# four-layer graph network with layer normalisation over 128 graphs

A Trainium2 kernel in raw Bass, and a series of changes to it. Each change is traced through the code, then its result is given.

The kernel keeps the node features `x` of 128 graphs on chip and runs four graph layers, each in its own `nc.Block()`, or in two for layer 2, in which the engines run separate instruction streams. A setup block loads weights, features and the first adjacency groups, prepares `wac` and the node mask, and fills `bn6` with per-graph statistics through `stats`. Layers 1 to 3 mostly walk 16 pairs of groups of four graphs: the tensor engine multiplies into PSUM banks, the scalar and vector engines evacuate them, and the results are added into `x` or stored. `layernorm_scales` and `layernorm_std` turn `bn6` into the scale and bias of the next layer. Within a block, order between engines, DMA queues and dependent steps of one engine comes from counted semaphores such as `s_w`, `s_bn`, `s_p1` and `s_c1`.

## The inputs

The reference program's inputs, by name, type and shape:

~~~text
x: float32 [128, 128, 64]
adj: float32 [128, 128, 128]
nodemask: float32 [128, 128]
L0_gnn_W1: float32 [128, 192]
L0_gnn_b1: float32 [192]
L0_gnn_W2: float32 [192, 64]
L0_gnn_b2: float32 [64]
L1_gnn_W0: float32 [64, 128]
L1_gnn_b0: float32 [128]
L1_gnn_W1: float32 [128, 128]
L1_gnn_b1: float32 [128]
L1_gnn_W2: float32 [128, 128]
L1_gnn_b2: float32 [128]
L1_gnn_Wout: float32 [128, 64]
L1_gnn_bout: float32 [64]
L2_gnn_weight: float32 [64, 64]
L2_gnn_bias: float32 [64]
L2_gnn_gamma: float32 [64]
L2_gnn_beta: float32 [64]
L3_gnn_t: float32 []
L3_gnn_W1: float32 [128, 64]
L3_gnn_b1: float32 [64]
L3_gnn_W2: float32 [64, 64]
L3_gnn_b2: float32 [64]
L3_gnn_E1: float32 [128, 64]
L3_gnn_be1: float32 [64]
L3_gnn_E2: float32 [64, 1]
L3_gnn_be2: float32 [1]
~~~

## The kernel

This version passes the check below. Parts that the changes do not touch are left out, as marked.

~~~python
import concourse.bass as bass
from concourse import mybir
from contextlib import ExitStack
F32 = mybir.dt.float32
F16 = mybir.dt.float16
I32 = mybir.dt.int32
ALU = mybir.AluOpType
ACT = mybir.ActivationFunctionType
AX = mybir.AxisListType
def gnn_stack_kernel(nc, a, out):
    B, N, F = a["x"].shape
    H = a["L0_gnn_W2"].shape[0]
    D1 = a["L1_gnn_W0"].shape[1]
    GS = 4
    NG = B // GS
    NI = NG // 2
    BANKS = [(0, 0, 2), (1, 2, 2), (5, 4, 2), (6, 6, 1)]
    SC = 7
    MAXC = -(-N // SC)
    DIV, SH = 9363, 16
    EPS = 1e-5
    KEY = 257.0
    XC = 512
    NXC = B * F // XC
    GX = XC // F
    ctx = ExitStack()
    with ctx:
        def sb(name, shape, dt=F32):
            return ctx.enter_context(nc.sbuf_tensor(name, shape, dt))
        def sem(name):
            return ctx.enter_context(nc.semaphore(name))
# ... lines 32 to 63 left out
        l3w2 = sb("l3w2", [F + 1, F])
        nm_in = sb("nm_in", [B, N])
        nm = sb("nm", [N, B])
        rcnt = sb("rcnt", [N, 1])
        cnt_col = sb("cnt_col", [N, 1])
# ... lines 69 to 95 left out
        hn = sb("hn", [N, 2, (GS + 1) * F])
        hT = hT0
        msg = adj_in
        hid = acc[:, 0:2, 0:GS * N]
        upd = acc[:, 2:4, 0:GS * F]
        ss = sb("ss", [N, B])
        tmp = rs[:, :, :, :, :].rearrange("p u q t j -> p (u q t j)")[:, 0:8 * XC].bitcast(F32)\
            .rearrange("p (a c) -> p a c", c=XC)
        stat = sb("stat", [N, 6, F])
        bank = [ctx.enter_context(nc.psum_tensor(f"bank{n}", [N, 512], F32)) for n in range(8)]
        adj_v = a["adj"].rearrange("b i j -> i b j")
        x_v = a["x"].rearrange("b n f -> n b f")
        out_v = out.rearrange("b n f -> n b f")
        x3 = x[:, :].rearrange("p (b f) -> p b f", f=F)
        ds = bass.ds
        s_w = sem("weights_loaded")
        s_x = [sem(f"x_loaded{n}") for n in range(4)]
        s_adj = [sem(f"adj_loaded{p}") for p in range(2)]
        s_const = sem("constants_made")
        s_pstep = sem("pool_setup_step")
        s_vstep = sem("vector_setup_step")
        s_wmax = sem("weight_max_ready")
        s_wall = sem("weight_max_spread")
        s_nmT = sem("nodemask_transposed")
        s_nm = sem("nodemask_copied")
        s_cnt = sem("nodemask_counted")
        s_bn = sem("layernorm_stats_made")
        s_lnstep = sem("layernorm_step")
        s_var64 = sem("variances_ready")
        s_std = sem("std_ready")
        s_rstd = sem("rstd_ready")
        s_ln = sem("layernorm_scales_ready")
        def row(ap, n):
            return ap.rearrange("(a n) -> a n", a=1)
        def spread(ap, n):
            return ap.unsqueeze(0).broadcast_to([N, n])
        loads = [
            (w1a[:, :], a["L0_gnn_W1"][0:F, :]), (w1b[:, :], a["L0_gnn_W1"][F:2 * F, :]),
            (wac[F:F + 1, 0:H], row(a["L0_gnn_b1"], H)),
            (w2a[:, :], a["L0_gnn_W2"][0:N, :]), (w2b[0:H - N, :], a["L0_gnn_W2"][N:H, :]),
            (w2b[H - N:H - N + 1, :], row(a["L0_gnn_b2"], F)),
            (l1w0[0:F, :], a["L1_gnn_W0"]), (l1w0[F:F + 1, :], row(a["L1_gnn_b0"], D1)),
            (l1w1[:, :], a["L1_gnn_W1"]), (l1w2[:, :], a["L1_gnn_W2"]), (l1wo[:, :], a["L1_gnn_Wout"]),
            (l1b1[:, :], spread(a["L1_gnn_b1"], D1)), (l1b2[:, :], spread(a["L1_gnn_b2"], D1)),
            (l1bo[:, :], spread(a["L1_gnn_bout"], F)),
            (l2w[0:F, :], a["L2_gnn_weight"]), (l2w[F:F + 1, :], row(a["L2_gnn_bias"], F)),
            (gamma[:, :], spread(a["L2_gnn_gamma"], F)), (beta[:, :], spread(a["L2_gnn_beta"], F)),
            (l3w1[:, :], a["L3_gnn_W1"]), (l3b1[:, :], a["L3_gnn_b1"].rearrange("(n a) -> n a", a=1)),
            (l3w2[0:F, :], a["L3_gnn_W2"]), (l3w2[F:F + 1, :], row(a["L3_gnn_b2"], F)),
            (nm_in[:, :], a["nodemask"]),
        ]
        ALL_W = 16 * len(loads)
        def load_adj(eng, g, p):
            eng.dma_start(adj_in[:, p, :].rearrange("i (b j) -> i b j", j=N), adj_v[:, ds(GS * g, GS), :])\
               .then_inc(s_adj[p], 16)
        def layernorm_std(act, n):
            act.wait_ge(s_var64, n)
            nc.scalar.activation(std[:, :], var[:, :], ACT.Sqrt, bias=eps_col[:, 0:1], scale=1.0 / F)\
              .then_inc(s_std, 1)
        def layernorm_scales(dve, n):
            v = nc.vector
            m0, q0, m1, q1 = (bn6[:, :, k] for k in (1, 2, 4, 5))
            v.tensor_tensor(msum[:, :], m0, m1, ALU.add)
            v.tensor_tensor(dif[:, :], m0, m1, ALU.subtract)
            v.tensor_tensor(var[:, :], q0, q1, ALU.add).then_inc(s_lnstep, 1)
            dve.wait_ge(s_lnstep, 2 * n - 1)
            v.scalar_tensor_tensor(out=dif[:, :], in0=dif[:, :], scalar=F / 4.0, in1=dif[:, :],
                                   op0=ALU.mult, op1=ALU.mult).then_inc(s_lnstep, 1)
            dve.wait_ge(s_lnstep, 2 * n)
            v.tensor_tensor(var[:, :], var[:, :], dif[:, :], ALU.add).then_inc(s_var64, 1)
            dve.wait_ge(s_std, n)
            v.reciprocal(rstd[:, :], std[:, :]).then_inc(s_rstd, 1)
            dve.wait_ge(s_rstd, n)
            v.scalar_tensor_tensor(out=nmr[:, :], in0=msum[:, :], scalar=-0.5, in1=rstd[:, :],
                                   op0=ALU.mult, op1=ALU.mult).then_inc(s_ln, 1)
        def stats(b):
            return nc.vector.bn_stats(bn6[:, ds(b, 1), :].rearrange("p a t -> p (a t)"), x[:, ds(b * F, F)])
        with nc.Block() as block:
            @block.sync
            def _(sp):
                load_adj(sp, 0, 0)
                for n in range(4):
                    sp.dma_start(x3[:, 32 * n:32 * n + 32, :], x_v[:, 32 * n:32 * n + 32, :]).then_inc(s_x[n], 16)
                load_adj(sp, 1, 1)
            @block.gpsimd
            def _(pool):
                g = nc.gpsimd
                g.memset(ident[:, :], 0.0)
                g.memset(ident16[:, :], 0.0)
                g.memset(rankw[:, :], 1.0).then_inc(s_pstep, 1)
                pool.wait_ge(s_pstep, 1)
                for m in (ident, ident16):
                    g.affine_select(out=m[:, :], in_=m[:, :], compare_op=ALU.not_equal, fill=1.0,
                                    base=0, pattern=[[-1, N]], channel_multiplier=1)
                g.affine_select(out=rankw[:, :], in_=rankw[:, :], compare_op=ALU.is_ge, fill=0.0,
                                base=0, pattern=[[1, N]], channel_multiplier=-1).then_inc(s_pstep, 1)
                pool.wait_ge(s_pstep, 2)
                g.affine_select(out=rankw[:, :], in_=rankw[:, :], compare_op=ALU.not_equal, fill=KEY,
                                base=0, pattern=[[-1, N]], channel_multiplier=1)
                g.memset(ones16[:, :], 1.0)
                g.memset(ones[:, :], 1.0)
                g.memset(eps_col[:, :], EPS)
                g.memset(hn[:, :, 0:F], 0.0)
                g.iota(key_i[:, :], pattern=[[SC, MAXC + 1]], base=int(KEY), channel_multiplier=0)\
                 .then_inc(s_const, 1)
                pool.wait_ge(s_wmax, 1)
                g.partition_all_reduce(wmax_all[:, :], wmax[:, :], N, bass.bass_isa.ReduceOp.max)\
                 .then_inc(s_wall, 1)
            @block.scalar
            def _(act):
                for dst, src in loads:
                    act.dma_start(dst, src).then_inc(s_w, 16)
                act.wait_ge(s_const, 1)
                layernorm_std(act, 1)
            @block.tensor
            def _(pe):
                pe.wait_ge(s_const, 1)
                pe.wait_ge(s_w, ALL_W)
                nc.tensor.transpose(bank[0][:, 0:N], nm_in[:, :], ident[:, :]).then_inc(s_nmT, 1)
                pe.wait_ge(s_nm, 1)
                nc.tensor.matmul(bank[1][:, 0:B], ones[:, :], nm[:, :], start=True, stop=True).then_inc(s_cnt, 1)
            @block.vector
            def _(dve):
                v = nc.vector
                steps = [0]
                def settled(ins):
                    steps[0] += 1
                    ins.then_inc(s_vstep, 1)
                    dve.wait_ge(s_vstep, steps[0])
                v.memset(wmax[:, :], 0.0)
                v.memset(hT0[F:F + 1, :, :], 1.0)
                v.memset(wac[F:F + 1, H:2 * H], 0.0)
                dve.wait_ge(s_w, ALL_W)
                settled(v.tensor_tensor(wac[0:F, 0:H], w1a[:, :], w1b[:, :], ALU.add))
                v.tensor_copy(wac[0:F, H:2 * H], w1b[:, :])
                settled(v.tensor_scalar(wac[:, 0:H], wac[:, 0:H], -1.0, None, ALU.mult))
                v.tensor_reduce(wmax[0:F + 1, :], wac[:, :], AX.X, ALU.max, apply_absolute_value=True)\
                 .then_inc(s_wmax, 1)
                dve.wait_ge(s_nmT, 1)
                v.tensor_copy(nm[:, :], bank[0][:, 0:B]).then_inc(s_nm, 1)
                dve.wait_ge(s_cnt, 1)
                settled(v.tensor_reduce(cnt_col[:, :], bank[1][:, 0:B], AX.X, ALU.add))
                v.reciprocal(rcnt[:, :], cnt_col[:, :])
                dve.wait_ge(s_wall, 1)
                settled(v.tensor_scalar(wmax_all[:, :], wmax_all[:, :], 2.0 ** -60, None, ALU.max))
                settled(v.tensor_scalar(wexp[:, :].bitcast(I32), wmax_all[:, :].bitcast(I32), 0x7F800000, None,
                                        ALU.bitwise_and))
                v.tensor_scalar(unscale[:, :], wexp[:, :], -(2.0 ** -8), None, ALU.mult)
                settled(v.reciprocal(wscale[:, :], wexp[:, :]))
                settled(v.tensor_scalar(wscale[:, :], wscale[:, :], 2.0 ** 8, None, ALU.mult))
                settled(v.tensor_scalar(wac[:, :], wac[:, :], wscale[0:F + 1, :], None, ALU.mult))
                dve.wait_ge(s_const, 1)
                v.tensor_copy(slot_key[:, :], key_i[:, :])
                for n in range(4):
                    dve.wait_ge(s_x[n], 16)
                    with dve.Fori(0, 4) as j:
                        for e in range(8):
                            last = stats(32 * n + 8 * j + e)
                        last.then_inc(s_bn, 1)
                dve.wait_ge(s_bn, 16)
                layernorm_scales(dve, 1)
        s_adjTp = sem("adj_transposed")
        s_sg = sem("sign_made")
        s_mask = sem("mask_made")
        s_rank = sem("ranks_made")
        s_rs = sem("ranks_copied")
        s_deg = sem("degree_row_copied")
        s_nop = sem("slot_count_step")
        s_n = sem("slot_counts_ready")
        s_np = sem("padding_counted")
        s_npad = sem("padding_copied")
        s_h = sem("h_normalised")
        s_hTp = sem("h_transposed")
        s_hT = sem("h_transpose_copied")
        s_AC = sem("AC_product_made")
# ... lines 271 to 274 left out
        s_done = [sem(f"edges_in_bank{k}") for k, _, _ in BANKS]
        s_free = [sem(f"bank{k}_summed") for k, _, _ in BANKS]
        s_half = sem("neighbour_sums_paired")
        s_hm = sem("neighbour_sum_ready")
# ... lines 279 to 282 left out
        s_bn0 = sem("layer1_stats_made")
        pT, pU = bank[2][:, 0:2 * N], bank[7][:, 0:F]
        pA3, pDeg, pH, pAC, pPad = bank[3], bank[4], bank[4], bank[2], bank[4]
        def known(v):
            return isinstance(v, int)
        def pe_adj(pe, g, p, use):
            pe.wait_ge(s_adj[p], use * 16 + 16)
# ... lines 290 to 313 left out
        def pe_ac(pe, b, g, p, q):
            pe.wait_ge(s_hT, g + 1)
            pe.wait_ge(s_hi, b)
            if not (known(b) and b < 4):
                pe.wait_ge(s_hmT, b - 3)
            nc.tensor.matmul(pAC[:, 0:2 * H], hT0[:, p, q * N:(q + 1) * N], wac[:, :], start=True, stop=True)\
              .then_inc(s_AC, 1)
        def pe_transpose_sum(pe, b, par):
            pe.wait_ge(s_hm, b + 1)
            if not (known(b) and b + 4 > B):
                pe.wait_ge(s_hi, b + 4)
            else:
# ... lines 326 to 334 left out
        def pe_chunk(pe, q, c, cnt, prev):
            pe.reg_mov(prev, cnt)
            pe.reg_add(cnt, cnt, 1)
            for k, (n_bank, first, slots) in enumerate(BANKS):
                ps = bank[n_bank]
                pe.wait_ge(s_free[k], prev)
# ... lines 341 to 366 left out
        def all_iterations(eng, body):
            around(0, body)
            with eng.Fori(1, NI - 1) as i:
                around(i, body)
            around(NI - 1, body)
# ... lines 372 to 396 left out
        def act_pad(act, g, p):
            act.wait_ge(s_np, g + 1)
            nc.scalar.activation(neg_pad[:, p, :], pPad[:, 0:GS], ACT.Copy, scale=0.25).then_inc(s_npad, 1)
# ... lines 400 to 424 left out
        def dve_counts(dve, g):
# ... lines 426 to 431 left out
            dve.wait_ge(s_nop, 4 * g + 2)
            nc.vector.tensor_scalar(maxdeg_i[:, :], maxdeg[:, :], float(DIV), None, ALU.mult).then_inc(s_nop, 1)
            dve.wait_ge(s_nop, 4 * g + 3)
            nc.vector.tensor_scalar(chunks[:, ds(g * GS, GS)], maxdeg_i[:, :], SH, None, ALU.arith_shift_right)\
# ... lines 436 to 441 left out
        def dve_onehot(p, q, c):
            nc.vector.tensor_scalar(onehot[:, ds(c * (SC * N), SC * N)],
                                    rs[:, p, q, :, :].rearrange("p t j -> p (t j)"),
                                    slot_key[:, ds(c, 1)], None, ALU.is_equal).then_inc(s_G, 1)
        def dve_slots(dve, b, g, u, q, cnt, prev):
            dve.wait_ge(s_acc0, b + 1)
# ... lines 448 to 471 left out
        def dve_update(dve, b):
            xb = x[:, ds(b * F, F)]
            dve.wait_ge(s_x0, b)
            dve.wait_ge(s_W2, b + 1)
            nc.vector.tensor_tensor(xb, pU, xb, ALU.add).then_inc(s_x0, 1)
            if not (known(b) and b == 0):
                stats(b - 1)
        def pool_low(pool, b, q):
            pool.wait_ge(s_hi, b + 1)
            nc.gpsimd.tensor_tensor(ac_lo[:, q, :], ac32[:, q % 2, :], ac_hi[:, q, :], ALU.subtract)\
              .then_inc(s_lo, 1)
# ... lines 483 to 492 left out
        with nc.Block() as block:
            @block.sync
            def _(sp):
                with sp.Fori(1, NI) as i:
                    for p in range(2):
                        sp.wait_ge(s_adjTp, 2 * i + p - 1)
                        load_adj(sp, 2 * i + p, p)
            @block.tensor
            def _(pe):
                cnt, prev = pe.alloc_register("pe_chunk"), pe.alloc_register("pe_chunk_before")
                pe.reg_mov(cnt, 0)
                pe_adj(pe, 0, 0, 0)
                pe_rank(pe, 0, 0)
                pe_pad(pe, 0, 0)
                pe_ac(pe, 0, 0, 0, 0)
                pe_ac(pe, 1, 0, 0, 1)
                def step(b, g, u, q, nxt, p, use):
                    if nxt is not None:
                        if q == 0:
                            pe_adj(pe, nxt, p, use)
                        if q == 1:
                            pe_rank(pe, nxt, p)
                        if q == 3:
                            pe_pad(pe, nxt, p)
                    if not (known(b) and b + 2 >= B):
                        pe_ac(pe, b + 2, *group_of(b, g, u, q, -2))
                    def between():
                        if not (known(b) and b < 1):
                            pe_transpose_sum(pe, b - 1, (q - 1) % 2)
                        if not (known(b) and b < 2):
                            pe_update(pe, b - 2, *group_of(b, g, u, q, 2))
                    pe_slots(pe, b, g, q, cnt, prev, between)
                all_iterations(pe, step)
                pe_transpose_sum(pe, B - 1, 1)
                pe_update(pe, B - 2, NG - 1, 1, 2)
                pe_update(pe, B - 1, NG - 1, 1, 3)
            @block.scalar
            def _(act):
                act_h(act, 0)
                act_adj(act, 0, 0)
                act_h(act, 1)
                act_rank(act, 0, 0)
                act_degrees(act, 0, 0, None)
                act_pad(act, 0, 0)
                act_ac(act, 0, 0)
                act_ac(act, 1, 1)
                act_init(act, 0, 0, 0, 0)
                def step(b, g, u, q, nxt, p, use):
                    if nxt is not None:
                        if q == 0:
                            act_adj(act, nxt, p)
                        if q == 1:
                            act_rank(act, nxt, p)
                        if q == 3:
                            act_degrees(act, nxt, p, None if known(nxt) and nxt < 2 else GS * nxt - GS)
                    if not (known(b) and b + 2 >= B):
                        act_ac(act, b + 2, (q + 2) % GS)
                    if nxt is not None and q == 3:
                        act_pad(act, nxt, p)
                    if not (known(b) and b + 1 >= B):
                        act_init(act, b + 1, *group_of(b, g, u, q, -1))
                    if q == 1 and not (known(g) and g + 2 >= NG):
                        act_h(act, g + 2)
                    if not (known(b) and b < 1):
                        act_sum(act, b - 1, *group_of(b, g, u, q, 1)[1:])
                all_iterations(act, step)
                act_sum(act, B - 1, 1, 3)
            @block.vector
            def _(dve):
                cnt, prev = dve.alloc_register("dve_chunk"), dve.alloc_register("dve_chunk_before")
                dve.reg_mov(cnt, 0)
                dve_counts(dve, 0)
                dve.wait_ge(s_rs, 1)
                dve_onehot(0, 0, 0)
                def step(b, g, u, q, nxt, p, use):
                    if nxt is not None and q == 2:
                        dve_counts(dve, nxt)
                    dve_slots(dve, b, g, u, q, cnt, prev)
                    if not (known(b) and b < 2):
                        dve_update(dve, b - 2)
                all_iterations(dve, step)
                for b in range(B - 2, B):
                    dve_update(dve, b)
                dve.wait_ge(s_x0, B)
                stats(B - 1).then_inc(s_bn0, 1)
            @block.gpsimd
            def _(pool):
                total = pool.alloc_register("pool_chunks")
                pool.reg_mov(total, 0)
                pool_low(pool, 0, 0)
                pool_low(pool, 1, 1)
                def step(b, g, u, q, nxt, p, use):
                    if not (known(b) and b + 2 >= B):
                        pool_low(pool, b + 2, (q + 2) % GS)
                    pool_sum(pool, b, g, q, total)
                all_iterations(pool, step)
        s_hn1 = [sem(f"l1_h_normalised{u}") for u in range(2)]
        s_p1 = [sem(f"l1_stage_done{u}") for u in range(2)]
        s_c1 = [sem(f"l1_stage_copied{u}") for u in range(2)]
        s_t1 = [sem(f"l1_update_step{u}") for u in range(2)]
        s_bn1 = sem("layer2_stats_made")
        ST = 8
        def norm_graph(s_done, u, b, q, last):
            ins = nc.scalar.activation(hn[:, u, (q + 1) * F:(q + 2) * F], x[:, ds((b + q) * F, F)], ACT.Relu,
                                       bias=nmr[:, ds(b + q, 1)], scale=rstd[:, ds(b + q, 1)])
            if last:
                ins.then_inc(s_done, 1)
        def grp(u, i):
            return 2 * i + u
        with nc.Block() as block:
            @block.tensor
            def _(pe):
                turn = [pe.alloc_register(f"l1_turn{u}") for u in range(2)]
                for u in range(2):
                    pe.reg_mov(turn[u], 1)
                with pe.Fori(0, NI) as i:
                    for st in range(ST):
                        for u in range(2):
                            ps = bank[4 * u + (st % 2)]
                            b0 = GS * grp(u, i)
                            pe.wait_ge(s_c1[u], ST * i + st)
                            if st == 0:
                                pe.wait_ge(s_hn1[u], turn[u])
                                pe.reg_add(turn[u], turn[u], 1)
                            for q in range(GS):
                                cols = slice(q * N, (q + 1) * N)
                                if st == 0:
                                    last = nc.tensor.transpose(ps[0:F, cols], hn[:, u, (q + 1) * F:(q + 2) * F], ident[:, :])
                                elif st == 1:
                                    last = nc.tensor.matmul(ps[:, cols], hT[:, u, cols], l1w0[:, :], start=True, stop=True)
                                elif st in (2, 4, 6):
                                    last = nc.tensor.matmul(ps[:, cols], msg[:, u, cols],
                                                            adjT[:, ds((b0 + q) * N, N)], start=True, stop=True)
                                elif st in (3, 5):
                                    w = l1w1 if st == 3 else l1w2
                                    last = nc.tensor.matmul(ps[:, cols], hid[:, u, cols], w[:, :], start=True, stop=True)
                                else:
                                    last = nc.tensor.matmul(ps[:, q * F:(q + 1) * F], hid[:, u, cols], l1wo[:, :],
                                                            start=True, stop=True)
                            last.then_inc(s_p1[u], 1)
            @block.scalar
            def _(act):
                layernorm_std(act, 2)
                act.wait_ge(s_ln, 2)
                for u in range(2):
                    for q in range(GS):
                        norm_graph(s_hn1[u], u, GS * u, q, q == GS - 1)
                def group_pair(i, more):
                    for st in range(ST):
                        for u in range(2):
                            if st in (0, 2, 4, 6):
                                act.wait_ge(s_p1[u], ST * i + st + 1)
                            ps = bank[4 * u + (st % 2)]
                            if st == 0:
                                nc.scalar.activation(hT[0:F, u, :], ps[0:F, :], ACT.Copy).then_inc(s_c1[u], 1)
                            elif st in (2, 4, 6):
                                nc.scalar.activation(hid[:, u, :], ps[:, :], ACT.Relu).then_inc(s_c1[u], 1)
                            elif more:
                                q = st // 2
                                norm_graph(s_hn1[u], u, GS * grp(u, i + 1), q, q == GS - 1)
                with act.Fori(0, NI - 1) as i:
                    group_pair(i, True)
                group_pair(NI - 1, False)
            @block.vector
            def _(dve):
                dve.wait_ge(s_bn0, 1)
                layernorm_scales(dve, 2)
                def group_pair(i):
                    for st in (1, 3, 5):
                        for u in range(2):
                            ps = bank[4 * u + (st % 2)]
                            dve.wait_ge(s_p1[u], ST * i + st + 1)
                            if st == 1:
                                nc.vector.tensor_copy(msg[:, u, :], ps[:, :]).then_inc(s_c1[u], 1)
                            else:
                                bias = l1b1 if st == 3 else l1b2
                                nc.vector.tensor_tensor(
                                    msg[:, u, :].rearrange("p (q d) -> p q d", q=GS),
                                    ps[:, :].rearrange("p (q d) -> p q d", q=GS),
                                    bias[:, :].unsqueeze(1).broadcast_to([N, GS, D1]), ALU.add).then_inc(s_c1[u], 1)
                    for u in range(2):
                        ps = bank[4 * u + 1]
                        b0 = GS * grp(u, i)
                        up3 = upd[:, u, :].rearrange("p (q f) -> p q f", q=GS)
                        xg = x[:, ds(b0 * F, GS * F)]
                        dve.wait_ge(s_p1[u], ST * i + ST)
                        nc.vector.tensor_tensor(up3, ps[:, 0:GS * F].rearrange("p (q f) -> p q f", q=GS),
                                                l1bo[:, :].unsqueeze(1).broadcast_to([N, GS, F]), ALU.add)\
                          .then_inc(s_c1[u], 1)
                        dve.wait_ge(s_c1[u], ST * i + ST)
                        nc.vector.tensor_tensor(up3, up3, nm[:, ds(b0, GS)].unsqueeze(2).broadcast_to([N, GS, F]),
                                                ALU.mult).then_inc(s_t1[u], 1)
                        dve.wait_ge(s_t1[u], 2 * i + 1)
                        nc.vector.tensor_tensor(xg, xg, upd[:, u, :], ALU.add).then_inc(s_t1[u], 1)
                def pair_stats(i):
                    for e in range(2 * GS):
                        last = stats(2 * GS * i + e)
                    return last
                with dve.Fori(0, NI) as i:
                    group_pair(i)
                    for u in range(2):
                        dve.wait_ge(s_t1[u], 2 * i + 2)
                    pair_stats(i).then_inc(s_bn1, 1)
        s_hn2 = [sem(f"l2_h_normalised{u}") for u in range(2)]
        s_p2 = [sem(f"l2_stage_done{u}") for u in range(2)]
        s_c2 = [sem(f"l2_stage_copied{u}") for u in range(2)]
        s_q2 = [sem(f"l2_squares_made{u}") for u in range(2)]
        s_n2 = [sem(f"l2_row_sums_made{u}") for u in range(2)]
        with nc.Block() as block:
            @block.tensor
            def _(pe):
                with pe.Fori(0, NI) as i:
                    for st in range(2):
                        for u in range(2):
                            ps = bank[4 * u + st]
                            b0 = GS * grp(u, i)
                            pe.wait_ge(s_c2[u], 2 * i + st)
                            if st == 0:
                                pe.wait_ge(s_hn2[u], i + 1)
                            for q in range(GS):
                                cols = slice(q * N, (q + 1) * N)
                                if st == 0:
                                    hq = hn[:, u, (q + 1) * F:(q + 2) * F]
                                    nc.tensor.matmul(ps[0:F, cols], hq, adjT[:, ds((b0 + q) * N, N)],
                                                     start=True, stop=False)
                                    last = nc.tensor.matmul(ps[0:F, cols], hq, ident[:, :], start=False, stop=True)
                                else:
                                    last = nc.tensor.matmul(ps[:, q * F:(q + 1) * F], hT[:, u, cols], l2w[:, :],
                                                            start=True, stop=True)
                            last.then_inc(s_p2[u], 1)
            @block.scalar
            def _(act):
                layernorm_std(act, 3)
                act.wait_ge(s_ln, 3)
                for u in range(2):
                    for q in range(GS):
                        norm_graph(s_hn2[u], u, GS * u, q, q == GS - 1)
                def group_pair(i, more):
                    if more:
                        for u in range(2):
                            act.wait_ge(s_p2[u], 2 * i + 1)
                            for q in range(GS):
                                norm_graph(s_hn2[u], u, GS * grp(u, i + 1), q, q == GS - 1)
                    for u in range(2):
                        b0 = GS * grp(u, i)
                        act.wait_ge(s_p2[u], 2 * i + 2)
                        nc.scalar.activation(y[:, ds(b0 * F, GS * F)], bank[4 * u + 1][:, 0:GS * F], ACT.Copy)
                        act.wait_ge(s_n2[u], i)
                        nc.scalar.activation(upd[:, u, :], bank[4 * u + 1][:, 0:GS * F], ACT.Square)\
                          .then_inc(s_c2[u], 1)
                with act.Fori(0, NI - 1) as i:
                    group_pair(i, True)
                group_pair(NI - 1, False)
            @block.vector
            def _(dve):
                dve.wait_ge(s_bn1, NI)
                layernorm_scales(dve, 3)
                with dve.Fori(0, NI) as i:
                    for u in range(2):
                        dve.wait_ge(s_p2[u], 2 * i + 1)
                        nc.vector.tensor_copy(hT[0:F, u, :], bank[4 * u][0:F, :]).then_inc(s_c2[u], 1)
                    for u in range(2):
                        dve.wait_ge(s_c2[u], 2 * i + 2)
                        nc.vector.tensor_reduce(ss[:, ds(GS * grp(u, i), GS)],
                                                upd[:, u, :].rearrange("p (q f) -> p q f", q=GS), AX.X, ALU.add)\
                          .then_inc(s_n2[u], 1)
        s_nrm = sem("row_norms_ready")
# ... lines 760 to 774 left out
        def yc(c):
            return y[:, ds(c * XC, XC)]
        def g3(ap):
            return ap.rearrange("p (g f) -> p g f", f=F)
        def per_graph(t, c):
            return t[:, ds(c * GX, GX)].unsqueeze(2).broadcast_to([N, GX, F])
        def per_feature(t):
            return t.unsqueeze(1).broadcast_to([N, GX, F])
        with nc.Block() as block:
            @block.tensor
            def _(pe):
                def add(ps, k, src, ready, done, first, last):
                    pe.wait_ge(ready, k + 1)
                    nc.tensor.matmul(ps[:, :], ones[:, :], src, start=first, stop=last).then_inc(done, 1)
                for ps, off, ready, done in ((bank[0], 0, s_ym, s_yms), (bank[1], 2, s_dm, s_dms)):
                    add(ps, 0, tmp[:, off, :], ready, done, True, False)
                    for k in range(1, NXC):
                        add(ps, k, tmp[:, off + k % 2, :], ready, done, False, k == NXC - 1)
            @block.vector
            def _(dve):
                v = nc.vector
                steps = [0]
                def settled(ins):
                    steps[0] += 1
                    ins.then_inc(s_vb, 1)
                    dve.wait_ge(s_vb, steps[0])
                dve.wait_ge(s_nrm, 1)
                settled(v.tensor_scalar(ss[:, :], ss[:, :], 1e-12, None, ALU.max))
                settled(v.reciprocal(ss[:, :], ss[:, :]))
                with dve.Fori(0, NXC) as c:
                    v.tensor_tensor(g3(yc(c)), g3(yc(c)), per_graph(ss, c), ALU.mult).then_inc(s_y, 1)
                dve.wait_ge(s_yms, NXC)
                settled(v.tensor_reduce(stat[:, 0, :], bank[0][:, :].rearrange("p (g f) -> p f g", f=F), AX.X, ALU.add))
                v.tensor_scalar(stat[:, 1, :], stat[:, 0, :], rcnt[:, :], None, ALU.mult).then_inc(s_mean, 1)
                dve.wait_ge(s_mean, 1)
                with dve.Fori(0, NXC) as c:
                    v.tensor_tensor(g3(yc(c)), g3(yc(c)), per_feature(stat[:, 1, :]), ALU.subtract).then_inc(s_d, 1)
                dve.wait_ge(s_dms, NXC)
                settled(v.tensor_reduce(stat[:, 2, :], bank[1][:, :].rearrange("p (g f) -> p f g", f=F), AX.X, ALU.add))
                settled(v.tensor_scalar(stat[:, 3, :], stat[:, 2, :], rcnt[:, :], None, ALU.mult))
                dve.wait_ge(s_var, 1)
                settled(v.reciprocal(stat[:, 5, :], stat[:, 4, :]))
                settled(v.tensor_tensor(stat[:, 5, :], stat[:, 5, :], gamma[:, :], ALU.mult))
                with dve.Fori(0, NXC) as c:
                    v.tensor_tensor(g3(yc(c)), g3(yc(c)), per_feature(stat[:, 5, :]), ALU.mult).then_inc(s_ya, 1)
                with dve.Fori(0, NXC) as c:
                    xc = x[:, ds(c * XC, XC)]
                    dve.wait_ge(s_yc, c + 1)
                    v.scalar_tensor_tensor(out=xc, in0=yc(c), scalar=0.0, in1=xc, op0=ALU.max, op1=ALU.add)\
                     .then_inc(s_xn, 1)
                    dve.wait_ge(s_xn, c + 1)
                    for e in range(GX):
                        last = stats(c * GX + e)
                    last.then_inc(s_bn2, 1)
                dve.wait_ge(s_bn2, NXC)
                layernorm_scales(dve, 4)
            @block.scalar
            def _(act):
                act.activation(ss[:, :], ss[:, :], ACT.Sqrt).then_inc(s_nrm, 1)
                for c in range(NXC):
                    act.wait_ge(s_d, c + 1)
                    if c >= 2:
                        act.wait_ge(s_dms, c - 1)
                    act.activation(tmp[:, 2 + c % 2, :], yc(c), ACT.Square).then_inc(s_dq, 1)
                act.wait_ge(s_vb, 5)
                act.activation(stat[:, 4, :], stat[:, 3, :], ACT.Sqrt, bias=eps_col[:, 0:1]).then_inc(s_var, 1)
                layernorm_std(act, 4)
            @block.gpsimd
            def _(pool):
                g = nc.gpsimd
                for c in range(NXC):
                    pool.wait_ge(s_y, c + 1)
                    if c >= 2:
                        pool.wait_ge(s_yms, c - 1)
                    g.tensor_tensor(g3(tmp[:, c % 2, :]), g3(yc(c)), per_graph(nm, c), ALU.mult).then_inc(s_ym, 1)
                for c in range(NXC):
                    pool.wait_ge(s_dq, c + 1)
                    t = g3(tmp[:, 2 + c % 2, :])
                    g.tensor_tensor(t, t, per_graph(nm, c), ALU.mult).then_inc(s_dm, 1)
                with pool.Fori(0, NXC) as c:
                    pool.wait_ge(s_ya, c + 1)
                    g.tensor_tensor(g3(yc(c)), g3(yc(c)), per_feature(beta[:, :]), ALU.add).then_inc(s_yb, 1)
                    pool.wait_ge(s_yb, c + 1)
                    g.tensor_tensor(g3(yc(c)), g3(yc(c)), per_graph(nm, c), ALU.mult).then_inc(s_yc, 1)
        s_hn3 = [sem(f"l3_h_normalised{u}") for u in range(2)]
        s_p3 = [sem(f"l3_stage_done{u}") for u in range(2)]
        s_c3 = [sem(f"l3_stage_copied{u}") for u in range(2)]
        s_out = [sem(f"stored{u}") for u in range(2)]
        with nc.Block() as block:
            @block.tensor
            def _(pe):
                with pe.Fori(0, NI) as i:
                    for st in range(3):
                        for u in range(2):
                            ps = bank[4 * u + st]
                            b0 = GS * grp(u, i)
                            pe.wait_ge(s_c3[u], 3 * i + st)
                            if st == 0:
                                pe.wait_ge(s_hn3[u], i + 1)
                                for q in range(GS):
                                    cols = slice(q * N, (q + 1) * N)
                                    hq = hn[:, u, (q + 1) * F:(q + 2) * F]
                                    nc.tensor.matmul(ps[:, cols], hn[:, u, q * F:(q + 2) * F],
                                                     adjT[:, ds((b0 + q) * N, N)], start=True, stop=True)
                                    last = nc.tensor.transpose(ps[0:F, cols], hq, ident[:, :])
                            elif st == 1:
                                last = nc.tensor.matmul(ps[0:F, :], l3w1[:, :], msg[:, u, :], start=True, stop=True)
                            else:
                                for q in range(GS):
                                    cols = slice(q * N, (q + 1) * N)
                                    last = nc.tensor.matmul(ps[:, q * F:(q + 1) * F], hT[:, u, cols], l3w2[:, :],
                                                            start=True, stop=True)
                            last.then_inc(s_p3[u], 1)
            @block.scalar
            def _(act):
                nc.scalar.activation(std[:, 0:1], eps_col[:, 0:1], ACT.Tanh)
                act.wait_ge(s_ln, 4)
                for u in range(2):
                    for q in range(GS):
                        norm_graph(s_hn3[u], u, GS * u, q, q == GS - 1)
                def group_pair(i, more):
                    for u in range(2):
                        act.wait_ge(s_p3[u], 3 * i + 2)
                        nc.scalar.activation(hT[0:F, u, :], bank[4 * u + 1][0:F, :], ACT.Tanh, bias=l3b1[:, 0:1])\
                          .then_inc(s_c3[u], 1)
                        if more:
                            for q in range(GS):
                                norm_graph(s_hn3[u], u, GS * grp(u, i + 1), q, q == GS - 1)
                with act.Fori(0, NI - 1) as i:
                    group_pair(i, True)
                group_pair(NI - 1, False)
            @block.vector
            def _(dve):
                with dve.Fori(0, NI) as i:
                    for u in range(2):
                        dve.wait_ge(s_p3[u], 3 * i + 1)
                        nc.vector.tensor_copy(msg[:, u, :], bank[4 * u][:, :]).then_inc(s_c3[u], 1)
                    for u in range(2):
                        dve.wait_ge(s_p3[u], 3 * i + 3)
                        dve.wait_ge(s_out[u], 16 * i)
                        nc.vector.tensor_tensor(upd[:, u, :], bank[4 * u + 2][:, 0:GS * F],
                                                x[:, ds(GS * grp(u, i) * F, GS * F)], ALU.add).then_inc(s_c3[u], 1)
            @block.sync
            def _(sp):
                with sp.Fori(0, NI) as i:
                    for u in range(2):
                        sp.wait_ge(s_c3[u], 3 * i + 3)
                        sp.dma_start(out_v[:, ds(GS * grp(u, i), GS), :],
                                     upd[:, u, :].rearrange("p (q f) -> p q f", q=GS)).then_inc(s_out[u], 16)
                for u in range(2):
                    sp.wait_ge(s_out[u], 16 * NI)
_INS = ["x", "adj", "nodemask", "L0_gnn_W1", "L0_gnn_b1", "L0_gnn_W2", "L0_gnn_b2",
        "L1_gnn_W0", "L1_gnn_b0", "L1_gnn_W1", "L1_gnn_b1", "L1_gnn_W2", "L1_gnn_b2",
        "L1_gnn_Wout", "L1_gnn_bout", "L2_gnn_weight", "L2_gnn_bias", "L2_gnn_gamma",
        "L2_gnn_beta", "L3_gnn_W1", "L3_gnn_b1", "L3_gnn_W2", "L3_gnn_b2"]
_OUTS = [((128, 128, 64), "float32")]
def kernel(**inputs):
# ... lines 932 to 937 left out
    for name in _INS:
        v = _np.ascontiguousarray(inputs[name])
        arrays[f"in_{name}_dram"] = v
        args[name] = nc.dram_tensor(f"in_{name}_dram", v.shape, _mybir.dt.from_np(v.dtype), kind="ExternalInput").ap()
    outs = [nc.dram_tensor(f"out_{i}_dram", s, _mybir.dt.from_np(_np.dtype(d)), kind="ExternalOutput").ap()
# ... lines 943 to 947 left out
~~~

## The check

Each version is built for the chip and then run in the instruction-level simulator with its race detector on. The run must end, and the outputs must be finite and agree with the reference within bounds. A version can fail by a data race (a PSUM bank conflict among them), a semaphore race, a deadlock, NaN or inf, wrong values, a read of memory that it has not written, or a refusal by the build. The simulator fills memory that was never written with NaN and refuses most reads of bytes that still belong to an earlier tile.

## Change 1, to the kernel above

This one passes the check and is taken as given; a later change starts from it.

~~~diff
--- before.py
+++ after.py
@@ -108,7 +108,8 @@
         out_v = out.rearrange("b n f -> n b f")
         x3 = x[:, :].rearrange("p (b f) -> p b f", f=F)
         ds = bass.ds
-        s_w = sem("weights_loaded")
+        s_w0 = sem("layer0_weights_loaded")
+        s_w = sem("later_weights_loaded")
         s_x = [sem(f"x_loaded{n}") for n in range(4)]
         s_adj = [sem(f"adj_loaded{p}") for p in range(2)]
         s_const = sem("constants_made")
~~~

## Change 2, to the kernel above

~~~diff
--- before.py
+++ after.py
@@ -657,7 +657,12 @@
             def _(dve):
                 dve.wait_ge(s_bn0, 1)
                 layernorm_scales(dve, 2)
-                def group_pair(i):
+                dve.wait_ge(s_w, ALL_W)
+                def pair_stats(i, first, count):
+                    for e in range(first, first + count):
+                        last = stats(2 * GS * i + e)
+                    return last
+                def group_pair(i, before):
                     for st in (1, 3, 5):
                         for u in range(2):
                             ps = bank[4 * u + (st % 2)]
@@ -670,29 +675,34 @@
                                     msg[:, u, :].rearrange("p (q d) -> p q d", q=GS),
                                     ps[:, :].rearrange("p (q d) -> p q d", q=GS),
                                     bias[:, :].unsqueeze(1).broadcast_to([N, GS, D1]), ALU.add).then_inc(s_c1[u], 1)
+                        if before is not None:
+                            if st == 1:
+                                for u in range(2):
+                                    dve.wait_ge(s_t1[u], 2 * i)
+                            last = pair_stats(before, {1: 0, 3: 3, 5: 6}[st], {1: 3, 3: 3, 5: 2}[st])
+                            if st == 5:
+                                last.then_inc(s_bn1, 1)
+                    up3 = [upd[:, u, :].rearrange("p (q f) -> p q f", q=GS) for u in range(2)]
                     for u in range(2):
-                        ps = bank[4 * u + 1]
-                        b0 = GS * grp(u, i)
-                        up3 = upd[:, u, :].rearrange("p (q f) -> p q f", q=GS)
-                        xg = x[:, ds(b0 * F, GS * F)]
                         dve.wait_ge(s_p1[u], ST * i + ST)
-                        nc.vector.tensor_tensor(up3, ps[:, 0:GS * F].rearrange("p (q f) -> p q f", q=GS),
+                        nc.vector.tensor_tensor(up3[u], bank[4 * u + 1][:, 0:GS * F].rearrange("p (q f) -> p q f", q=GS),
                                                 l1bo[:, :].unsqueeze(1).broadcast_to([N, GS, F]), ALU.add)\
                           .then_inc(s_c1[u], 1)
+                    for u in range(2):
                         dve.wait_ge(s_c1[u], ST * i + ST)
-                        nc.vector.tensor_tensor(up3, up3, nm[:, ds(b0, GS)].unsqueeze(2).broadcast_to([N, GS, F]),
+                        nc.vector.tensor_tensor(up3[u], up3[u],
+                                                nm[:, ds(GS * grp(u, i), GS)].unsqueeze(2).broadcast_to([N, GS, F]),
                                                 ALU.mult).then_inc(s_t1[u], 1)
+                    for u in range(2):
+                        xg = x[:, ds(GS * grp(u, i) * F, GS * F)]
                         dve.wait_ge(s_t1[u], 2 * i + 1)
                         nc.vector.tensor_tensor(xg, xg, upd[:, u, :], ALU.add).then_inc(s_t1[u], 1)
-                def pair_stats(i):
-                    for e in range(2 * GS):
-                        last = stats(2 * GS * i + e)
-                    return last
-                with dve.Fori(0, NI) as i:
-                    group_pair(i)
-                    for u in range(2):
-                        dve.wait_ge(s_t1[u], 2 * i + 2)
-                    pair_stats(i).then_inc(s_bn1, 1)
+                group_pair(0, None)
+                with dve.Fori(1, NI) as i:
+                    group_pair(i, i - 1)
+                for u in range(2):
+                    dve.wait_ge(s_t1[u], 2 * NI)
+                pair_stats(NI - 1, 0, 2 * GS).then_inc(s_bn1, 1)
         s_hn2 = [sem(f"l2_h_normalised{u}") for u in range(2)]
         s_p2 = [sem(f"l2_stage_done{u}") for u in range(2)]
         s_c2 = [sem(f"l2_stage_copied{u}") for u in range(2)]
~~~

The change spreads each pair's layer-1 `stats` over the next pair's stages, issues the two groups' update steps alternately, and makes the vector engine wait on `s_w`. Two things are to be checked: whether every deferred `stats` reads `x` only after the `s_t1` increment of the add that wrote it, and whether `s_bn1` reaches `NI` only once all of `bn6` is written.

`s_t1[u]` gets two increments per pair, one on the `ALU.mult` and one on the add that writes `xg`, so after pair i-1 it stands at 2i. The body for pair i waits `dve.wait_ge(s_t1[u], 2 * i)` for both groups at stage 1, before its first `pair_stats`. The three calls take 3, 3 and 2 graphs from offsets 0, 3 and 6, so all eight graphs of pair i-1 are read after their adds. Pair i's own adds write other columns of `x`. The same wait precedes the rewrite of `upd[:, u, :]`. After the loop the wait is for 2 * NI = 32, the full total.

`s_bn1` is incremented on the eighth `stats` of a pair in each of the 15 trips of `dve.Fori(1, NI)`, and once on the last of the closing eight, which makes 16 = `NI`. VectorE's queue is strict FIFO and an increment fires when its instruction completes, so 16 follows all 128 writes of `bn6`. `dve.wait_ge(s_bn1, NI)` stands before `layernorm_scales(dve, 3)`. The new `s_w` wait asks for 23 * 16 = 368, which the scalar queue's loads supply.

Verdict: it passes the check.

Result: the version passed the check.

## Change 3, on top of change 2

~~~diff
--- before.py
+++ after.py
@@ -108,7 +108,8 @@
         out_v = out.rearrange("b n f -> n b f")
         x3 = x[:, :].rearrange("p (b f) -> p b f", f=F)
         ds = bass.ds
-        s_w = sem("weights_loaded")
+        s_w0 = sem("layer0_weights_loaded")
+        s_w = sem("later_weights_loaded")
         s_x = [sem(f"x_loaded{n}") for n in range(4)]
         s_adj = [sem(f"adj_loaded{p}") for p in range(2)]
         s_const = sem("constants_made")
@@ -129,11 +130,14 @@
             return ap.rearrange("(a n) -> a n", a=1)
         def spread(ap, n):
             return ap.unsqueeze(0).broadcast_to([N, n])
-        loads = [
+        loads0 = [
             (w1a[:, :], a["L0_gnn_W1"][0:F, :]), (w1b[:, :], a["L0_gnn_W1"][F:2 * F, :]),
             (wac[F:F + 1, 0:H], row(a["L0_gnn_b1"], H)),
             (w2a[:, :], a["L0_gnn_W2"][0:N, :]), (w2b[0:H - N, :], a["L0_gnn_W2"][N:H, :]),
             (w2b[H - N:H - N + 1, :], row(a["L0_gnn_b2"], F)),
+            (nm_in[:, :], a["nodemask"]),
+        ]
+        loads = [
             (l1w0[0:F, :], a["L1_gnn_W0"]), (l1w0[F:F + 1, :], row(a["L1_gnn_b0"], D1)),
             (l1w1[:, :], a["L1_gnn_W1"]), (l1w2[:, :], a["L1_gnn_W2"]), (l1wo[:, :], a["L1_gnn_Wout"]),
             (l1b1[:, :], spread(a["L1_gnn_b1"], D1)), (l1b2[:, :], spread(a["L1_gnn_b2"], D1)),
@@ -142,8 +146,8 @@
             (gamma[:, :], spread(a["L2_gnn_gamma"], F)), (beta[:, :], spread(a["L2_gnn_beta"], F)),
             (l3w1[:, :], a["L3_gnn_W1"]), (l3b1[:, :], a["L3_gnn_b1"].rearrange("(n a) -> n a", a=1)),
             (l3w2[0:F, :], a["L3_gnn_W2"]), (l3w2[F:F + 1, :], row(a["L3_gnn_b2"], F)),
-            (nm_in[:, :], a["nodemask"]),
         ]
+        ALL_W0 = 16 * len(loads0)
         ALL_W = 16 * len(loads)
         def load_adj(eng, g, p):
             eng.dma_start(adj_in[:, p, :].rearrange("i (b j) -> i b j", j=N), adj_v[:, ds(GS * g, GS), :])\
@@ -177,6 +181,8 @@
                 for n in range(4):
                     sp.dma_start(x3[:, 32 * n:32 * n + 32, :], x_v[:, 32 * n:32 * n + 32, :]).then_inc(s_x[n], 16)
                 load_adj(sp, 1, 1)
+                for dst, src in loads:
+                    sp.dma_start(dst, src).then_inc(s_w, 16)
             @block.gpsimd
             def _(pool):
                 g = nc.gpsimd
@@ -203,14 +209,14 @@
                  .then_inc(s_wall, 1)
             @block.scalar
             def _(act):
-                for dst, src in loads:
-                    act.dma_start(dst, src).then_inc(s_w, 16)
+                for dst, src in loads0:
+                    act.dma_start(dst, src).then_inc(s_w0, 16)
                 act.wait_ge(s_const, 1)
                 layernorm_std(act, 1)
             @block.tensor
             def _(pe):
                 pe.wait_ge(s_const, 1)
-                pe.wait_ge(s_w, ALL_W)
+                pe.wait_ge(s_w0, ALL_W0)
                 nc.tensor.transpose(bank[0][:, 0:N], nm_in[:, :], ident[:, :]).then_inc(s_nmT, 1)
                 pe.wait_ge(s_nm, 1)
                 nc.tensor.matmul(bank[1][:, 0:B], ones[:, :], nm[:, :], start=True, stop=True).then_inc(s_cnt, 1)
@@ -225,12 +231,20 @@
                 v.memset(wmax[:, :], 0.0)
                 v.memset(hT0[F:F + 1, :, :], 1.0)
                 v.memset(wac[F:F + 1, H:2 * H], 0.0)
-                dve.wait_ge(s_w, ALL_W)
+                def x_stats(n):
+                    dve.wait_ge(s_x[n], 16)
+                    for b in range(n * B // 4, (n + 1) * B // 4):
+                        last = stats(b)
+                    last.then_inc(s_bn, 1)
+                x_stats(0)
+                x_stats(1)
+                dve.wait_ge(s_w0, ALL_W0)
                 settled(v.tensor_tensor(wac[0:F, 0:H], w1a[:, :], w1b[:, :], ALU.add))
                 v.tensor_copy(wac[0:F, H:2 * H], w1b[:, :])
                 settled(v.tensor_scalar(wac[:, 0:H], wac[:, 0:H], -1.0, None, ALU.mult))
                 v.tensor_reduce(wmax[0:F + 1, :], wac[:, :], AX.X, ALU.max, apply_absolute_value=True)\
                  .then_inc(s_wmax, 1)
+                x_stats(2)
                 dve.wait_ge(s_nmT, 1)
                 v.tensor_copy(nm[:, :], bank[0][:, 0:B]).then_inc(s_nm, 1)
                 dve.wait_ge(s_cnt, 1)
@@ -246,13 +260,8 @@
                 settled(v.tensor_scalar(wac[:, :], wac[:, :], wscale[0:F + 1, :], None, ALU.mult))
                 dve.wait_ge(s_const, 1)
                 v.tensor_copy(slot_key[:, :], key_i[:, :])
-                for n in range(4):
-                    dve.wait_ge(s_x[n], 16)
-                    with dve.Fori(0, 4) as j:
-                        for e in range(8):
-                            last = stats(32 * n + 8 * j + e)
-                        last.then_inc(s_bn, 1)
-                dve.wait_ge(s_bn, 16)
+                x_stats(3)
+                dve.wait_ge(s_bn, 4)
                 layernorm_scales(dve, 1)
         s_adjTp = sem("adj_transposed")
         s_sg = sem("sign_made")
@@ -605,6 +614,7 @@
                 turn = [pe.alloc_register(f"l1_turn{u}") for u in range(2)]
                 for u in range(2):
                     pe.reg_mov(turn[u], 1)
+                pe.wait_ge(s_w, ALL_W)
                 with pe.Fori(0, NI) as i:
                     for st in range(ST):
                         for u in range(2):
~~~

The change splits the weight loads between the scalar queue with `s_w0` and the sync queue with `s_w`, and moves the first `stats` among the setup steps. Two things are to be checked: whether every reader of a buffer in `loads` is ordered after `s_w` reaches `ALL_W`, and whether `s_bn` at 4 covers every `bn6` write that `layernorm_scales` reads.

The new `loads` has 16 transfers, all issued by sync, so `ALL_W` is 256 and only the landing of every one reaches it. The tensor engine reads `l1w0`, `l1w1`, `l1w2`, `l1wo`, `l2w`, `l3w1` and `l3w2` behind `pe.wait_ge(s_w, ALL_W)`. The vector engine reads `l1b1`, `l1b2`, `l1bo` and `gamma` behind its own wait in the layer-1 block. Pool reads `beta` after `s_ya`, which the vector engine increments later still, and the scalar engine reads `l3b1` after `s_p3`, which the tensor engine increments. Every reader is therefore ordered.

Each `x_stats(n)` waits for `s_x[n]`, runs `stats` on the 32 graphs from 32n, and increments `s_bn` on the last. Calls 0 to 3 give exactly 4 increments over graphs 0 to 127. VectorE's queue is strict FIFO, so `dve.wait_ge(s_bn, 4)` covers all of `bn6` before `layernorm_scales(dve, 1)`. The moved calls close no circle: `x_stats(2)` follows the `s_wmax` increment, and the transpose that raises `s_nmT` waits only for `s_const` and for `s_w0` at 7 * 16 = 112.

Verdict: it passes the check.

Result: the version passed the check.

## Change 4, on top of change 3

~~~diff
--- before.py
+++ after.py
@@ -614,7 +614,6 @@
                 turn = [pe.alloc_register(f"l1_turn{u}") for u in range(2)]
                 for u in range(2):
                     pe.reg_mov(turn[u], 1)
-                pe.wait_ge(s_w, ALL_W)
                 with pe.Fori(0, NI) as i:
                     for st in range(ST):
                         for u in range(2):
~~~

The change removes the tensor engine's wait on `s_w` before the layer-1 loop and leaves the vector engine's wait in place. Two things are to be checked: whether the first matmul of stage 1 is ordered after the load of `l1w0`, and whether the vector engine's wait, passed on through `s_c1`, orders the reads of `l1w1`, `l1w2` and `l1wo` after their loads.

In pair 0, stage 1 reads `l1w0` after `s_c1[u]` reaches 1, from the scalar engine's stage-0 copy. The scalar engine waited for `s_ln` at 2, which `layernorm_scales(dve, 2)` posts before `dve.wait_ge(s_w, ALL_W)`, so that chain does not carry the load. The sync queue does. It holds `loads`, then the adjacency loads of groups 2 to 31, each with 128 rows outermost on both sides and so on all 16 DMA engines. The Trainium skill's "DMA: Bandwidth & Descriptors" says that rings are consumed in order and that an engine's semaphore increment lands only after its every earlier write. `pe_adj` waits for `s_adj[p]` at `use * 16 + 16`, which is 32 or more from group 2 on. The tensor engine therefore starts layer 1 with `l1w0` landed.

Stage 2 needs `s_c1[u]` at 2, which is the vector engine's stage-1 copy, issued after its `s_w` wait. Stages 3, 5 and 7, which read `l1w1`, `l1w2` and `l1wo`, need 3, 5 and 7, all later in that chain. Their loads are ordered.

Verdict: it passes the check.

Result: the version passed the check.

## Change 5, on top of change 3

~~~diff
--- before.py
+++ after.py
@@ -244,7 +244,6 @@
                 settled(v.tensor_scalar(wac[:, 0:H], wac[:, 0:H], -1.0, None, ALU.mult))
                 v.tensor_reduce(wmax[0:F + 1, :], wac[:, :], AX.X, ALU.max, apply_absolute_value=True)\
                  .then_inc(s_wmax, 1)
-                x_stats(2)
                 dve.wait_ge(s_nmT, 1)
                 v.tensor_copy(nm[:, :], bank[0][:, 0:B]).then_inc(s_nm, 1)
                 dve.wait_ge(s_cnt, 1)
@@ -260,8 +259,13 @@
                 settled(v.tensor_scalar(wac[:, :], wac[:, :], wscale[0:F + 1, :], None, ALU.mult))
                 dve.wait_ge(s_const, 1)
                 v.tensor_copy(slot_key[:, :], key_i[:, :])
-                x_stats(3)
-                dve.wait_ge(s_bn, 4)
+                for n in range(4):
+                    dve.wait_ge(s_x[n], 16)
+                    with dve.Fori(0, 4) as j:
+                        for e in range(8):
+                            last = stats(32 * n + 8 * j + e)
+                        last.then_inc(s_bn, 1)
+                dve.wait_ge(s_bn, 16)
                 layernorm_scales(dve, 1)
         s_adjTp = sem("adj_transposed")
         s_sg = sem("sign_made")
~~~

The change drops `x_stats(2)` and `x_stats(3)`, keeps the first two calls, and adds the looped `stats` over all four quarters of `x` with a wait for 16 on `s_bn`. Two things are to be checked: whether `s_bn` at 16 means that the last `stats` has written `bn6`, and whether the second writes to the first quarters' `bn6` entries are ordered before `layernorm_scales`.

`x_stats(0)` and `x_stats(1)` each still end with `last.then_inc(s_bn, 1)`, which makes 2 increments. The loop adds one per trip of `dve.Fori(0, 4)` for four values of `n`, which makes 16 more and 18 in total. `s_bn` therefore stands at 2 + 12 = 14 after n = 2, and reaches 16 at trip j = 1 of n = 3. That increment sits on graph 96 + 8 + 7 = 111. The 16 `stats` of graphs 112 to 127 lie outside the count.

The rewrites of graphs 0 to 63 carry increments 3 to 10, below 16, so `dve.wait_ge(s_bn, 16)` orders them before `layernorm_scales`.

Its first instruction, `v.tensor_tensor(msum[:, :], m0, m1, ALU.add)`, reads columns 1 and 4 of `bn6` for all 128 graphs. Nothing awaited covers the writes from graph 112 on. The Trainium skill's "VectorE: DVE Perf Modes" reports that a same-engine read-after-write with no semaphore can read stale data, so queue order does not close the gap. The read of `bn6` races with those writes.

Verdict: it fails with a data race.

Result: the version failed with a data race.

~~~text
RaceCondition: Single-core race (core 0)
READ(bn6) without proper synchronization with prior op WRITE(bn6) which is DVE instruction #194, but this READ is only synchronized with DVE instructions through #193.
Prior Instruction I-609 : DVE BNStats out=[dt.float32@bn6_set:R[DVE_tmp_624][[768, 128], [1, 6]]] in=[dt.float32@x_all_set:R[DVE_tmp_618][[8192, 128], [1, 64]]] 
Current Instruction I-734 : DVE TensorTensor wait:S[layernorm_stats_made]>=16 out=[dt.float32@msum_set:[[128, 128], [1, 128]]] in=[dt.float32@bn6_set+1:[[768, 128], [6, 128]], dt.float32@bn6_set+4:[[768, 128], [6, 128]]] op=AluOpType.add 
~~~

## Change 6, on top of change 1

~~~diff
--- before.py
+++ after.py
@@ -130,11 +130,14 @@
             return ap.rearrange("(a n) -> a n", a=1)
         def spread(ap, n):
             return ap.unsqueeze(0).broadcast_to([N, n])
-        loads = [
+        loads0 = [
             (w1a[:, :], a["L0_gnn_W1"][0:F, :]), (w1b[:, :], a["L0_gnn_W1"][F:2 * F, :]),
             (wac[F:F + 1, 0:H], row(a["L0_gnn_b1"], H)),
             (w2a[:, :], a["L0_gnn_W2"][0:N, :]), (w2b[0:H - N, :], a["L0_gnn_W2"][N:H, :]),
             (w2b[H - N:H - N + 1, :], row(a["L0_gnn_b2"], F)),
+            (nm_in[:, :], a["nodemask"]),
+        ]
+        loads = [
             (l1w0[0:F, :], a["L1_gnn_W0"]), (l1w0[F:F + 1, :], row(a["L1_gnn_b0"], D1)),
             (l1w1[:, :], a["L1_gnn_W1"]), (l1w2[:, :], a["L1_gnn_W2"]), (l1wo[:, :], a["L1_gnn_Wout"]),
             (l1b1[:, :], spread(a["L1_gnn_b1"], D1)), (l1b2[:, :], spread(a["L1_gnn_b2"], D1)),
@@ -143,8 +146,8 @@
             (gamma[:, :], spread(a["L2_gnn_gamma"], F)), (beta[:, :], spread(a["L2_gnn_beta"], F)),
             (l3w1[:, :], a["L3_gnn_W1"]), (l3b1[:, :], a["L3_gnn_b1"].rearrange("(n a) -> n a", a=1)),
             (l3w2[0:F, :], a["L3_gnn_W2"]), (l3w2[F:F + 1, :], row(a["L3_gnn_b2"], F)),
-            (nm_in[:, :], a["nodemask"]),
         ]
+        ALL_W0 = 16 * len(loads0)
         ALL_W = 16 * len(loads)
         def load_adj(eng, g, p):
             eng.dma_start(adj_in[:, p, :].rearrange("i (b j) -> i b j", j=N), adj_v[:, ds(GS * g, GS), :])\
@@ -178,6 +181,8 @@
                 for n in range(4):
                     sp.dma_start(x3[:, 32 * n:32 * n + 32, :], x_v[:, 32 * n:32 * n + 32, :]).then_inc(s_x[n], 16)
                 load_adj(sp, 1, 1)
+                for dst, src in loads:
+                    sp.dma_start(dst, src).then_inc(s_w, 16)
             @block.gpsimd
             def _(pool):
                 g = nc.gpsimd
@@ -204,14 +209,14 @@
                  .then_inc(s_wall, 1)
             @block.scalar
             def _(act):
-                for dst, src in loads:
-                    act.dma_start(dst, src).then_inc(s_w, 16)
+                for dst, src in loads0:
+                    act.dma_start(dst, src).then_inc(s_w0, 16)
                 act.wait_ge(s_const, 1)
                 layernorm_std(act, 1)
             @block.tensor
             def _(pe):
                 pe.wait_ge(s_const, 1)
-                pe.wait_ge(s_w, ALL_W)
+                pe.wait_ge(s_w0, ALL_W0)
                 nc.tensor.transpose(bank[0][:, 0:N], nm_in[:, :], ident[:, :]).then_inc(s_nmT, 1)
                 pe.wait_ge(s_nm, 1)
                 nc.tensor.matmul(bank[1][:, 0:B], ones[:, :], nm[:, :], start=True, stop=True).then_inc(s_cnt, 1)
@@ -226,12 +231,20 @@
                 v.memset(wmax[:, :], 0.0)
                 v.memset(hT0[F:F + 1, :, :], 1.0)
                 v.memset(wac[F:F + 1, H:2 * H], 0.0)
-                dve.wait_ge(s_w, ALL_W)
+                def x_stats(n):
+                    dve.wait_ge(s_x[n], 16)
+                    for b in range(n * B // 4, (n + 1) * B // 4):
+                        last = stats(b)
+                    last.then_inc(s_bn, 1)
+                x_stats(0)
+                x_stats(1)
+                dve.wait_ge(s_w0, ALL_W0)
                 settled(v.tensor_tensor(wac[0:F, 0:H], w1a[:, :], w1b[:, :], ALU.add))
                 v.tensor_copy(wac[0:F, H:2 * H], w1b[:, :])
                 settled(v.tensor_scalar(wac[:, 0:H], wac[:, 0:H], -1.0, None, ALU.mult))
                 v.tensor_reduce(wmax[0:F + 1, :], wac[:, :], AX.X, ALU.max, apply_absolute_value=True)\
                  .then_inc(s_wmax, 1)
+                x_stats(2)
                 dve.wait_ge(s_nmT, 1)
                 v.tensor_copy(nm[:, :], bank[0][:, 0:B]).then_inc(s_nm, 1)
                 dve.wait_ge(s_cnt, 1)
@@ -247,13 +260,8 @@
                 settled(v.tensor_scalar(wac[:, :], wac[:, :], wscale[0:F + 1, :], None, ALU.mult))
                 dve.wait_ge(s_const, 1)
                 v.tensor_copy(slot_key[:, :], key_i[:, :])
-                for n in range(4):
-                    dve.wait_ge(s_x[n], 16)
-                    with dve.Fori(0, 4) as j:
-                        for e in range(8):
-                            last = stats(32 * n + 8 * j + e)
-                        last.then_inc(s_bn, 1)
-                dve.wait_ge(s_bn, 16)
+                x_stats(3)
+                dve.wait_ge(s_bn, 4)
                 layernorm_scales(dve, 1)
         s_adjTp = sem("adj_transposed")
         s_sg = sem("sign_made")
@@ -606,6 +614,7 @@
                 turn = [pe.alloc_register(f"l1_turn{u}") for u in range(2)]
                 for u in range(2):
                     pe.reg_mov(turn[u], 1)
+                pe.wait_ge(s_w, ALL_W)
                 with pe.Fori(0, NI) as i:
                     for st in range(ST):
                         for u in range(2):
~~~

The change moves the later layers' loads to the sync queue, puts the rest on `s_w0`, reorders the first `stats`, and adds a tensor-engine wait on `s_w`. Two things are to be checked: whether the vector engine's reads of `l1b1`, `l1b2` and `l1bo` are ordered after their loads through `s_p1`, and whether `s_bn` at 4 covers all of `bn6`.

In layer 1 the vector engine reads `l1b1` at stage 3 and `l1b2` at stage 5, after `dve.wait_ge(s_p1[u], ST * i + st + 1)`, which for pair 0 is 4 and 6. It reads `l1bo` after `s_p1[u]` at 8. Only the tensor engine's last instruction of a stage increments `s_p1[u]`, and that whole loop stands behind `pe.wait_ge(s_w, ALL_W)`. `ALL_W` is 16 * 16 = 256, the full sum of the transfers in `loads`, so even the first increment follows every load. `gamma` is read later on the vector engine, `beta` after `s_ya`, and `l3b1` after `s_p3`, all downstream of that wait.

`bn6` is filled by `x_stats(0)` to `x_stats(3)`. Each waits for its own `s_x[n]`, covers graphs 32n to 32n + 31 and increments `s_bn` once, on its last `stats`. The four increments equal the 4 in `dve.wait_ge(s_bn, 4)`. VectorE's queue is strict FIFO, so the fourth comes after all 128 writes, and `layernorm_scales(dve, 1)` reads a complete `bn6`.

Verdict: it passes the check.

Result: the version passed the check.
